# A change to a kernel

A Trainium2 kernel in Tile for eight cores. Each change is traced through the code before it is run; then its result is given, and at the end why.

## The inputs

From the reference program:

~~~python
kernel_name = 'mk_cond_resid_d1_seqx_r2_6301cc'
_drawn_inputs = setup_float32
def setup_float32(seed: int=0):
    np.random.seed(seed)
    _w = jnp.asarray
    def _rec_inputs():
        import jax
        import jax.numpy as jnp
        _rk = jax.random.key(0)
        x = -0.0002928 + 1 * jax.random.normal(jax.random.fold_in(_rk, 1), (8, 512, 512), jnp.float32)
        _lenS = 512 - jax.random.randint(jax.random.fold_in(_rk, 7), (8,), 0, max(1, 512 // 4) + 1, jnp.int32)
        _lenS2 = 512 - jax.random.randint(jax.random.fold_in(_rk, 8), (8,), 0, max(1, 512 // 4) + 1, jnp.int32)
        cond_1024 = 0.0061147 + 1.02565 * jax.random.normal(jax.random.fold_in(_rk, 11), (8, 512), jnp.float32)
        return (x, cond_1024)
    x, cond_1024 = _rec_inputs()
    def _L0_cond_setup():
        import jax, jax.numpy as jnp
        import numpy as np
        D_MODEL = 512
        NUM_HEADS = 16
        HEAD_DIM = D_MODEL // NUM_HEADS
        def _split_heads(t):
            B, S, _ = t.shape
            return t.reshape(B, S, NUM_HEADS, HEAD_DIM).transpose(0, 2, 1, 3)
        key = jax.random.key(0)
        ks = jax.random.split(key, 8)
        B, S = (4, 512)
        scale = 1.0 / np.sqrt(D_MODEL)
        return {'x': jax.random.normal(ks[0], (B, S, D_MODEL), jnp.float32), 'tokens': jax.random.normal(ks[1], (B, 1, D_MODEL), jnp.float32), 'Wq': jax.random.normal(ks[2], (D_MODEL, D_MODEL), jnp.float32) * scale, 'bq': jnp.zeros((D_MODEL,), jnp.float32), 'Wk': jax.random.normal(ks[3], (D_MODEL, D_MODEL), jnp.float32) * scale, 'bk': jnp.zeros((D_MODEL,), jnp.float32), 'Wv': jax.random.normal(ks[4], (D_MODEL, D_MODEL), jnp.float32) * scale, 'bv': jnp.zeros((D_MODEL,), jnp.float32)}
    _L0_cond_all = _L0_cond_setup()
    _L0_cond_in = {k: v for k, v in _L0_cond_all.items() if k in ('Wq', 'bq', 'Wk', 'bk', 'Wv', 'bv')}
    del _L0_cond_all
    return {'x': x, 'cond_1024': cond_1024, 'L0_cond_Wq': _L0_cond_in['Wq'], 'L0_cond_bq': _L0_cond_in['bq'], 'L0_cond_Wk': _L0_cond_in['Wk'], 'L0_cond_bk': _L0_cond_in['bk'], 'L0_cond_Wv': _L0_cond_in['Wv'], 'L0_cond_bv': _L0_cond_in['bv']}
def setup_float32(seed=0):
    import zlib
    import numpy as np
    out = dict(_drawn_inputs(seed))
    spreads = {'L0_cond_bq': (0.0, 0.38), 'L0_cond_bk': (0.0, 0.8), 'L0_cond_bv': (0.0, 0.1)}
    factors = {}
    for name, (base, spread) in spreads.items():
        noise = np.random.default_rng([zlib.crc32(name.encode()), seed]).standard_normal(out[name].shape)
        drawn = base * np.exp(spread * noise) if base else spread * noise
        out[name] = jnp.asarray(drawn.astype(out[name].dtype))
    for name, factor in factors.items():
        out[name] = (out[name] * factor).astype(out[name].dtype)
    return out
def setup_inputs():
    return {k: jnp.asarray(v).astype(jnp.bfloat16) for k, v in setup_float32(0).items()}
~~~

## The kernel

This version passes the check below.

~~~python
import math
import concourse.bass as bass
from concourse import mybir
from concourse.libnrt import (
    PhysicalAddress,
    get_dma_mask_from_physical,
    logical_to_physical_core_id,
)
from concourse.masks import make_identity
BF = mybir.dt.bfloat16
F32 = mybir.dt.float32
ACT = mybir.ActivationFunctionType
ALU = mybir.AluOpType
ENG = mybir.EngineType
R = 8
S = 512
D = 512
H = 16
HD = 32
P = 128
NT = S // P
NG = 4
ARMS = 128
HP = P // 2
HS = S // 2
XW = S + 16
NREC = (NG * NT + 1) * 4
SUM_MIN, SUM_MAX = 1e-30, 1e30
C2 = 2 * P
def input_shard_spec():
    return {}
def _peer(arm, rank):
    lg = arm.logical - arm.logical % 8 + rank
    phys = logical_to_physical_core_id(lg, node_id_4=arm.node_id_4, trn_type="TRN2")
    return PhysicalAddress.from_phys(phys, node_id=arm.node_id_4)
def _mask(arm, src, dst):
    return get_dma_mask_from_physical(_peer(arm, src).phys, _peer(arm, dst).phys)
def kernel(tc, ins, outs):
    nc = tc.nc
    x, cond = ins["x"], ins["cond_1024"]
    wq, wk, wv = ins["L0_cond_Wq"], ins["L0_cond_Wk"], ins["L0_cond_Wv"]
    bq, bv = ins["L0_cond_bq"], ins["L0_cond_bv"]
    ov = outs[0][:, :, :].rearrange("r (t p) d -> p t r d", p=P)
    scale = 1.0 / math.sqrt(HD)
    with (
        tc.sbuf_pool(name="const", bufs=1) as const,
        tc.sbuf_pool(name="work", bufs=3) as work,
        tc.sbuf_pool(name="probs", bufs=1) as probs,
        tc.psum_pool(name="ps_s", bufs=2) as ps_s,
        tc.psum_pool(name="ps_m", bufs=2) as ps_m,
    ):
        recv_a = [const.tile([P, R, 2, C2], BF, name=f"recv_a{k}") for k in range(2)]
        recv_b = [const.tile([P if k < NT - 1 else HP, R, C2], BF, name=f"recv_b{k}") for k in range(NT + 1)]
        xT = const.tile([P, NT, XW], BF, name="xT")
        w0T = [const.tile([P, NT, P], BF, name=f"w0T{k}") for k in range(2)]
        wqT = const.tile([P, NT, D - P], BF, name="wqT")
        wkT = const.tile([P, NT, D - P], BF, name="wkT")
        wvT = const.tile([P, NT, D], BF, name="wvT")
        w0 = const.tile([P, 2, D], BF, name="w0")
        xs = const.tile([P, NT, D], BF, name="xs")
        bvb = const.tile([P, D], BF, name="bvb")
        xb = const.tile([P, NT, D], F32, name="xb")
        xs2 = const.tile([HP, C2], BF, name="xs2")
        xb2 = const.tile([HP, C2], F32, name="xb2")
        bqT = const.tile([P, NT], BF, name="bqT")
        vsb = [const.tile([P, NT, H // 2, HD + 1], BF, name=f"vsb{c}") for c in range(2)]
        ident = const.tile([P, P], BF, name="ident")
        junk = const.tile([P, S], BF, name="junk")
        dummy = const.tile([P, 1], F32, name="dummy")
        recs = const.tile([P, NREC], F32, name="recs")
        in_range = const.tile([P, NREC], F32, name="in_range")
        flags = const.tile([P, R], F32, name="flags")
        xn = const.tile([P, NT, D], BF, name="xn")
        q_all = const.tile([P, NG, S], BF, name="q_all")
        k_all = const.tile([P, NG, S], BF, name="k_all")
        v_all = const.tile([P, NT, H, HD + 1], BF, name="v_all")
        ones = const.tile([P, 1], F32, name="ones")
        unsafe = const.tile([1, 1], mybir.dt.int32, name="unsafe")
        def piece_a(q):
            return recv_a[q // 2][:, 0, q % 2]
        nc.vector.memset(dummy[:], 0.0)
        with tc.manual_schedule(engines={ENG.SP, ENG.Pool, ENG.Activation}):
            nc.sync.dma_start(w0[:, 1], wk[0:P, :])
            nc.scalar.dma_start(w0[:, 0], wq[0:P, :])
            make_identity(nc, ident[:])
            for arm in tc.SwitchCoreId([ENG.SP, ENG.Pool], n=ARMS):
                me = arm.logical % R
                nc.sync.dma_start_transpose(xT[:, :, HS:S], x[me, 0:HS])
                nc.sync.dma_start_transpose(xT[:, :, 0:HS], x[me, HS:])
                nc.gpsimd.dma_start(
                    xT[:, :, S], cond[me].rearrange("(t p) -> p t", p=P), allow_slow_non_contiguous=True
                )
            nc.scalar.activation(dummy[:], dummy[:], ACT.Exp)
            nc.scalar.dma_start(bqT[:], bq[:].rearrange("(t p) -> p t", p=P), allow_slow_non_contiguous=True)
            nc.sync.dma_start_transpose(wkT[:], wk[P:D, :])
            nc.sync.dma_start_transpose(wqT[:], wq[P:D, :])
            nc.sync.dma_start_transpose(wvT[:], wv[:, :])
            for arm in tc.SwitchCoreId([ENG.SP], n=ARMS):
                me = arm.logical % R
                nc.sync.dma_start(xs[:], x[me].rearrange("(t p) d -> p t d", p=P))
                nc.sync.dma_start(xs2[:], x[me, S - HP :, C2:])
            nc.sync.dma_start(bvb[:], bv[:].partition_broadcast(P))
        nc.vector.memset(junk[:], 0.0)
        nc.gpsimd.memset(recs[HP:, NREC - 8 :], 1.0)
        nc.gpsimd.memset(flags[:], float(NREC))
        nc.gpsimd.memset(ones[:], 1.0)
        for c in range(2):
            nc.gpsimd.memset(vsb[c][:, :, :, HD : HD + 1], 1.0)
        for t in range(NT):
            nc.gpsimd.tensor_tensor(xb[:, t], xs[:, t], bvb[:], op=ALU.add)
        nc.gpsimd.tensor_tensor(xb2[:], xs2[:], bvb[0:HP, C2:], op=ALU.add)
        qT = [const.tile([P, S], BF, name=f"qT{g}") for g in range(NG)]
        kT = [const.tile([P, S], BF, name=f"kT{g}") for g in range(NG)]
        where = {}
        def w_cols(n, g):
            if g == 0:
                return w0T[n]
            return (wqT, wkT)[n][:, :, (g - 1) * P : g * P]
        def proj(n, g, half):
            w = w_cols(n, g)
            c0, c1 = (0, HS) if half else (HS, S + (n == 0))
            ps = ps_m.tile([P, HS + 1], F32, name="ps", tag="m")
            for kt in range(NT):
                nc.tensor.matmul(ps[:, 0 : c1 - c0], w[:, kt], xT[:, kt, c0:c1], start=kt == 0, stop=kt == NT - 1)
            ts = slice(half * HS, (half + 1) * HS)
            if n == 0:
                if not half:
                    nc.vector.scalar_tensor_tensor(
                        qb[:, g : g + 1], bqT[:, g : g + 1], 2.0, ps[:, HS : HS + 1], op0=ALU.mult, op1=ALU.add
                    )
                nc.vector.tensor_scalar(qT[g][:, ts], ps[:, 0:HS], qb[:, g : g + 1], None, op0=ALU.add)
            elif g == 0 and not half:
                nc.scalar.copy(kT[g][:, ts], ps[:, 0:HS])
            else:
                nc.vector.tensor_copy(kT[g][:, ts], ps[:, 0:HS])
        def proj_v(t, c):
            c0 = (t * P + HS) % S
            pv = ps_m.tile([P, C2], F32, name="pv", tag="m")
            for kt in range(NT):
                nc.tensor.matmul(
                    pv[:], xT[:, kt, c0 : c0 + P], wvT[:, kt, c * C2 : (c + 1) * C2], start=kt == 0, stop=kt == NT - 1
                )
            nc.vector.tensor_copy(vsb[c][:, t, :, 0:HD], pv[:].rearrange("p (h d) -> p h d", d=HD))
        def block(g, kts, qts):
            return [(4 * g + hh, kts, qts) for hh in range(4)]
        lo2, hi2, all4 = (0, 1), (2, 3), (0, 1, 2, 3)
        banks = [b for kts, qts in ((lo2, lo2), (lo2, hi2), (hi2, lo2), (hi2, hi2)) for b in block(0, kts, qts)]
        for g, qts in ((1, lo2), (1, hi2), (2, lo2), (3, lo2), (2, hi2)):
            banks += block(g, lo2, qts) + block(g, hi2, qts)
        banks += block(3, all4, (2,)) + block(3, all4, (3,))
        tiles = [banks[0:2], banks[2:4], banks[4:6]]
        tiles += [banks[b : b + 3] for b in range(6, len(banks) - 4, 3)]
        tiles += [banks[-4:-1], banks[-1:]]
        sc_of, pt_of = {}, {}
        def scores(i):
            tile = tiles[i]
            if i == len(tiles) - 1:
                sc = ps_m.tile([P, 1, S], F32, name="sl", tag="m")
            else:
                sc = ps_s.tile([P, 3, S], F32, name="s")
            sc_of[i] = sc
            pt_of[i] = probs.tile([P, len(tile), S], BF, name=f"pt{i}")
            for m in range(max(len(kts) for _, kts, _ in tile)):
                for b, (hd, kts, qts) in enumerate(tile):
                    if m >= len(kts):
                        continue
                    r = slice(hd % 4 * HD, (hd % 4 + 1) * HD)
                    n = len(qts) * P
                    nc.tensor.matmul(
                        sc[:, b, m * n : (m + 1) * n],
                        kT[hd // 4][r, kts[m] * P : (kts[m] + 1) * P],
                        qT[hd // 4][r, qts[0] * P : (qts[0] + len(qts)) * P],
                        start=True,
                        stop=True,
                        skip_group_check=True,
                    )
                    for j, q in enumerate(qts):
                        where[hd, kts[m], q] = (i, b, m * n + j * P)
        def exps(i, rows=slice(0, P)):
            n = len(tiles[i])
            if rows == slice(0, P):
                nc.scalar.activation(pt_of[i][:], sc_of[i][:, 0:n], ACT.Exp, scale=scale)
            else:
                dst, src = (
                    a.rearrange("p b (k q) -> p (b k) q", q=P)[:, :, rows] for a in (pt_of[i][:], sc_of[i][:, 0:n])
                )
                nc.scalar.activation(dst, src, ACT.Exp, scale=scale)
        def weigh(*units):
            n = P if units[0][1] is None else HP
            if units[0] in ((NG * NT - 2, None), (NG * NT - 1, 1)):
                acc = ps_s.tile([n, 1, 4, HD + 1], F32, name="acc", tag="s")
            else:
                acc = ps_m.tile([n, len(units), 4, HD + 1], F32, name="acc", tag="m")
            for u, (i, k) in enumerate(units):
                lo = (k or 0) * HP
                for hh in range(4):
                    for kt in range(NT):
                        pt, b, col = where[i // NT * 4 + hh, kt, i % NT]
                        nc.tensor.matmul(
                            acc[:, u, hh],
                            pt_of[pt][:, b, col + lo : col + lo + n],
                            vsb[i // NT // 2][:, kt, 4 * (i // NT % 2) + hh],
                            start=kt == 0,
                            stop=kt == NT - 1,
                            skip_group_check=True,
                        )
            c0 = 4 * (units[0][0] + (units[0][1] or 0))
            rec = recs[0:n, c0 : c0 + 4 * len(units)].rearrange("p (u h o) -> p u h o", h=4, o=1)
            nc.vector.reciprocal(rec, acc[:, :, :, HD : HD + 1])
            tmp = work.tile([n, len(units), 4, HD], F32, name="tmp")
            nc.vector.tensor_tensor(
                tmp[:], acc[:, :, :, 0:HD], rec.broadcast_to([n, len(units), 4, HD]), op=ALU.mult
            )
            for u, (i, k) in enumerate(units):
                g, q = divmod(i, NT)
                cs = slice((g % 2) * P, (g % 2 + 1) * P)
                add = nc.vector if i >= 3 * NT else nc.gpsimd
                if g < 2:
                    parts = [(slice(0, n), piece_a(q), xb[:, q])]
                elif q < NT - 1:
                    parts = [(slice(0, n), recv_b[q][:, 0], xb[:, q])]
                elif k is None:
                    parts = [
                        (slice(j * HP, (j + 1) * HP), recv_b[q + j][:, 0], xb[j * HP : (j + 1) * HP, q]) for j in range(2)
                    ]
                else:
                    parts = [(slice(0, n), recv_b[q + k][:, 0], xb2[:] if k else xb[0:HP, q])]
                for rows, dst, res in parts:
                    if res.shape[1] == D:
                        res = res[:, g * P : (g + 1) * P]
                    else:
                        res = res[:, cs]
                    add.tensor_tensor(dst[:, cs], tmp[rows, u].rearrange("p h d -> p (h d)"), res, op=ALU.add)
        qb = const.tile([P, NG], F32, name="qb")
        with tc.collective(replica_groups=[list(range(R))], shared_outs=[t[:] for t in recv_a + recv_b + [flags]], sems=10) as cc:
            done = cc.sems[8]
            def exchange(*pieces):
                for arm in tc.SwitchCoreId([ENG.Pool, ENG.SP], n=ARMS):
                    me = arm.logical % R
                    if me == 0 and pieces[0][0] == 0:
                        cc.wait_entry_barrier(synchronizes=[t[:] for t in recv_a + recv_b + [flags]])
                    for slot, buf, stores in pieces:
                        if me:
                            to = _peer(arm, 0)
                            cc.remote_dma(
                                buf(me),
                                buf(0),
                                remote_sem=cc.sems[slot],
                                local_sem=done,
                                pid=to.pnc,
                                routing_id=to.rid,
                                dma_engine_mask=_mask(arm, me, 0),
                            )
                        else:
                            n = sum(bin(_mask(arm, r, 0)).count("1") for r in range(1, R))
                            cc.wait_inc(cc.sems[slot], n, acquire=[src for _, src in stores])
                            for dst, src in stores:
                                if dst is None:
                                    continue
                                nc.sync.dma_start(dst, src)
            def send_a(k):
                exchange(
                    (
                        k,
                        lambda r: recv_a[k][:, r].rearrange("p t c -> p (t c)"),
                        [(ov[:, 2 * k + t, :, 0:C2], recv_a[k][:, :, t]) for t in range(2)],
                    )
                )
            def send_b01():
                def piece(q):
                    return 2 + q, lambda r: recv_b[q][:, r], [(ov[:, q, :, C2:D], recv_b[q][:])]
                exchange(piece(0), piece(1))
            def send_b2():
                def half(j):
                    rows = slice(j * HP, (j + 1) * HP)
                    return 4 + j, lambda r: recv_b[2][rows, r], [(ov[rows, 2, :, C2:D], recv_b[2][rows])]
                exchange(half(0), half(1))
            def send_b3(j):
                b = recv_b[3 + j]
                exchange((6 + j, lambda r: b[:, r], [(ov[j * HP : (j + 1) * HP, 3, :, C2:D], b[:])]))
            with tc.manual_schedule(engines={ENG.PE, ENG.Activation, ENG.DVE}):
                def spin(n):
                    warm = ps_m.tile([P, HS], F32, name="warm", tag="m")
                    for _ in range(n):
                        nc.tensor.matmul(warm[:], junk[:, 0:P], junk[:, 0:HS], start=True, stop=True)
                spin(10)
                for n in (1, 0):
                    tp = ps_s.tile([P, NT, P], BF, name="tp", tag="s")
                    for kt in range(NT):
                        nc.tensor.transpose(tp[:, kt], w0[:, n, kt * P : (kt + 1) * P], ident[:])
                    nc.vector.tensor_copy(w0T[n][:], tp[:])
                spin(2)
                proj(1, 0, 0)
                proj(0, 0, 0)
                scores(0)
                exps(0)
                plan = [
                    [(proj, 0, 0, 1)],
                    [(proj, 1, 0, 1)],
                    [(proj, 1, 1, 0)],
                    [(proj, 0, 1, 0)],
                    [(proj, 1, 1, 1), (proj_v, 0, 0)],
                    [(proj, 0, 1, 1), (proj_v, 1, 0)],
                    [(proj_v, 2, 0), (proj_v, 3, 0)],
                    [(proj, 1, 2, 0), (weigh, (0, None))],
                    [(proj, 0, 2, 0), (weigh, (1, None))],
                    [(proj, 1, 2, 1), (weigh, (4, None))],
                    [(proj, 1, 3, 0), (weigh, (5, None)), (send_a, 0)],
                    [(proj, 0, 3, 0), (weigh, (2, None))],
                    [(proj, 1, 3, 1), (weigh, (3, None))],
                    [(proj, 0, 2, 1), (weigh, (6, None))],
                    [(proj_v, 0, 1), (weigh, (7, None)), (send_a, 1)],
                    [(proj_v, 1, 1), (proj, 0, 3, 1)],
                    [(proj_v, 2, 1), (proj_v, 3, 1)],
                    [(weigh, (8, None), (9, None))],
                    [(weigh, (12, None), (13, None)), (send_b01,)],
                    [(spin, 4)],
                ]
                n = len(tiles)
                for w, fill in enumerate(plan):
                    scores(w + 1)
                    exps(w + 1)
                    for f, *a in fill:
                        f(*a)
                scores(n - 2)
                weigh((10, None), (11, None))
                scores(n - 1)
                for rows in (slice(0, HP), slice(HP, P)):
                    for i in (n - 2, n - 1):
                        exps(i, rows)
                weigh((14, None))
                send_b2()
                for k in range(2):
                    weigh((15, k))
                    send_b3(k)
            nc.vector.tensor_scalar(in_range[:], recs[:], 1.0 / SUM_MAX, 1.0 / SUM_MIN, op0=ALU.max, op1=ALU.min)
            nc.vector.scalar_tensor_tensor(
                in_range[:], in_range[:], 1.0, recs[:], op0=ALU.mult, op1=ALU.is_equal, accum_out=flags[:, 0:1]
            )
            exchange((9, lambda r: flags[:, r : r + 1], [(None, flags[:])]))
            for arm in tc.SwitchCoreId([ENG.Pool], n=ARMS):
                me = arm.logical % R
                if me:
                    cc.wait_inc(
                        done,
                        9 * bin(_mask(arm, me, 0)).count("1"),
                        acquire_for_writing=[t[:, 0] for t in recv_a + recv_b],
                        block_collective=True,
                    )
        total = ps_m.tile([1, R], F32, name="total", tag="m")
        nc.tensor.matmul(total[:], ones[:], flags[:], start=True, stop=True)
        count = work.tile([1, 1], F32, name="count")
        nc.vector.tensor_reduce(count[:], total[:], axis=mybir.AxisListType.X, op=ALU.add)
        nc.vector.tensor_scalar(unsafe[:], count[:], float(R * P * NREC), None, op0=ALU.not_equal)
        redo = nc.values_load(unsafe[0:1, 0:1], min_val=0, max_val=1)
        with tc.If(redo > 0):
            nc.gpsimd.memset(v_all[:, :, :, HD : HD + 1], 1.0)
            with tc.For_i(0, R, 1) as b:
                nc.gpsimd.dma_start(xn[:], x[bass.ds(b, 1)].rearrange("o (t p) d -> p (o t) d", p=P))
                nc.gpsimd.dma_start(
                    xT[:, :, S : S + 1],
                    cond[bass.ds(b, 1)].rearrange("o (t p) -> p t o", p=P),
                    allow_slow_non_contiguous=True,
                )
                with tc.For_i(0, NT, 1) as t:
                    ts = bass.ds(t * P, P)
                    xt = ps_m.tile([P, NT, P], BF, name="xt", tag="m")
                    for kt in range(NT):
                        nc.tensor.transpose(xt[:, kt], xn[:, bass.ds(t, 1), kt * P : (kt + 1) * P], ident[:])
                    nc.vector.tensor_copy(xT[:, :, ts], xt[:])
                    va = ps_m.tile([P, D], F32, name="va", tag="m")
                    for kt in range(NT):
                        nc.tensor.matmul(va[:], xT[:, kt, ts], wvT[:, kt], start=kt == 0, stop=kt == NT - 1)
                    nc.vector.tensor_copy(
                        v_all[:, bass.ds(t, 1), :, 0:HD], va[:].rearrange("p (o h d) -> p o h d", o=1, d=HD)
                    )
                pb = ps_m.tile([P, NG], F32, name="pb", tag="m")
                for g in range(NG):
                    for kt in range(NT):
                        nc.tensor.matmul(
                            pb[:, g : g + 1], w_cols(0, g)[:, kt], xT[:, kt, S : S + 1], start=kt == 0, stop=kt == NT - 1
                        )
                nc.vector.scalar_tensor_tensor(qb[:], bqT[:], 2.0, pb[:], op0=ALU.mult, op1=ALU.add)
                for g in range(NG):
                    for n in range(2):
                        ps = ps_m.tile([P, S], F32, name="ps", tag="m")
                        for kt in range(NT):
                            nc.tensor.matmul(ps[:], w_cols(n, g)[:, kt], xT[:, kt, 0:S], start=kt == 0, stop=kt == NT - 1)
                        if n == 0:
                            nc.vector.tensor_scalar(q_all[:, g], ps[:], qb[:, g : g + 1], None, op0=ALU.add)
                        else:
                            nc.vector.tensor_copy(k_all[:, g], ps[:])
                with tc.For_i(0, NT, 1) as q, tc.For_i(0, NG, 1) as g:
                    row = work.tile([P, P], BF, name="row")
                    res = work.tile([P, P], F32, name="res")
                    gs, g1, q1 = bass.ds(g * P, P), bass.ds(g, 1), bass.ds(q, 1)
                    nc.vector.tensor_tensor(res[:], xn[:, q1, gs], bvb[:, gs], op=ALU.add)
                    for hh in range(4):
                        r = slice(hh * HD, (hh + 1) * HD)
                        sc = ps_s.tile([P, S], F32, name="sc", tag="s")
                        qh = work.tile([HD, P], BF, name="qh")
                        kh = work.tile([HD, S], BF, name="kh")
                        nc.vector.tensor_copy(qh[:], q_all[r, g1, bass.ds(q * P, P)].rearrange("p o c -> p (o c)"))
                        nc.gpsimd.tensor_copy(kh[:], k_all[r, g1, :].rearrange("p o c -> p (o c)"))
                        nc.tensor.matmul(sc[:], qh[:], kh[:], start=True, stop=True)
                        peak = work.tile([P, 1], F32, name="peak")
                        nc.vector.tensor_reduce(peak[:], sc[:], axis=mybir.AxisListType.X, op=ALU.max)
                        nc.vector.tensor_scalar(peak[:], peak[:], -scale, None, op0=ALU.mult)
                        pr = work.tile([P, S], BF, name="pr")
                        nc.scalar.activation(pr[:], sc[:], ACT.Exp, bias=peak[:], scale=scale)
                        prt = ps_m.tile([P, NT, P], BF, name="prt", tag="m")
                        for kt in range(NT):
                            nc.tensor.transpose(prt[:, kt], pr[:, kt * P : (kt + 1) * P], ident[:])
                        prs = work.tile([P, NT, P], BF, name="prs")
                        nc.vector.tensor_copy(prs[:], prt[:])
                        av = ps_m.tile([P, HD + 1], F32, name="av", tag="m")
                        for kt in range(NT):
                            nc.tensor.matmul(
                                av[:], prs[:, kt], v_all[:, kt, bass.ds(g * 4 + hh, 1)], start=kt == 0, stop=kt == NT - 1
                            )
                        inv = work.tile([P, 1], F32, name="inv")
                        nc.vector.reciprocal(inv[:], av[:, HD : HD + 1])
                        nc.vector.scalar_tensor_tensor(
                            row[:, r], av[:, 0:HD], inv[:], res[:, r], op0=ALU.mult, op1=ALU.add
                        )
                    nc.gpsimd.dma_start(
                        outs[0][bass.ds(b, 1), bass.ds(q * P, P), gs].rearrange("o p d -> p (o d)"), row[:]
                    )
~~~

## The check

Each version is built for the chip and then run in the instruction-level simulator with its race detector on. The run must end, and the outputs must be finite and agree with the reference within bounds. A version can fail by a data race, a semaphore race, a deadlock, NaN or inf, wrong values, a read of memory that it has not written, or a refusal by the build. The simulator fills memory that was never written with NaN and refuses most reads of bytes that still belong to an earlier tile. Tile gives a tile its slot at its first write; tiles of one tag take their slots in the order in which the code first writes them, while other ready work may be reordered; a deadlock over slots is found when the kernel is built.

## Change 1, to the kernel above

~~~diff
--- before.py
+++ after.py
@@ -46,7 +46,7 @@
         tc.sbuf_pool(name="const", bufs=1) as const,
         tc.sbuf_pool(name="work", bufs=3) as work,
         tc.sbuf_pool(name="probs", bufs=1) as probs,
-        tc.psum_pool(name="ps_s", bufs=2) as ps_s,
+        tc.psum_pool(name="ps_s", bufs=3) as ps_s,
         tc.psum_pool(name="ps_m", bufs=2) as ps_m,
     ):
         recv_a = [const.tile([P, R, 2, C2], BF, name=f"recv_a{k}") for k in range(2)]
@@ -118,19 +118,20 @@
             return (wqT, wkT)[n][:, :, (g - 1) * P : g * P]
         def proj(n, g, half):
             w = w_cols(n, g)
-            c0, c1 = (0, HS) if half else (HS, S + (n == 0))
+            c0, c1 = (0, HS) if half else (HS, S + (n == 0 and g > 0))
             ps = ps_m.tile([P, HS + 1], F32, name="ps", tag="m")
             for kt in range(NT):
                 nc.tensor.matmul(ps[:, 0 : c1 - c0], w[:, kt], xT[:, kt, c0:c1], start=kt == 0, stop=kt == NT - 1)
             ts = slice(half * HS, (half + 1) * HS)
             if n == 0:
-                if not half:
+                if g and not half:
                     nc.vector.scalar_tensor_tensor(
                         qb[:, g : g + 1], bqT[:, g : g + 1], 2.0, ps[:, HS : HS + 1], op0=ALU.mult, op1=ALU.add
                     )
-                nc.vector.tensor_scalar(qT[g][:, ts], ps[:, 0:HS], qb[:, g : g + 1], None, op0=ALU.add)
-            elif g == 0 and not half:
-                nc.scalar.copy(kT[g][:, ts], ps[:, 0:HS])
+                if g == 0 and not half:
+                    nc.scalar.activation(qT[g][:, ts], ps[:, 0:HS], ACT.Identity, bias=qb[:, g : g + 1])
+                else:
+                    nc.vector.tensor_scalar(qT[g][:, ts], ps[:, 0:HS], qb[:, g : g + 1], None, op0=ALU.add)
             else:
                 nc.vector.tensor_copy(kT[g][:, ts], ps[:, 0:HS])
         def proj_v(t, c):
@@ -141,56 +142,40 @@
                     pv[:], xT[:, kt, c0 : c0 + P], wvT[:, kt, c * C2 : (c + 1) * C2], start=kt == 0, stop=kt == NT - 1
                 )
             nc.vector.tensor_copy(vsb[c][:, t, :, 0:HD], pv[:].rearrange("p (h d) -> p h d", d=HD))
-        def block(g, kts, qts):
-            return [(4 * g + hh, kts, qts) for hh in range(4)]
         lo2, hi2, all4 = (0, 1), (2, 3), (0, 1, 2, 3)
-        banks = [b for kts, qts in ((lo2, lo2), (lo2, hi2), (hi2, lo2), (hi2, hi2)) for b in block(0, kts, qts)]
+        blocks = [(0, lo2, lo2), (0, lo2, hi2), (0, hi2, lo2), (0, hi2, hi2)]
         for g, qts in ((1, lo2), (1, hi2), (2, lo2), (3, lo2), (2, hi2)):
-            banks += block(g, lo2, qts) + block(g, hi2, qts)
-        banks += block(3, all4, (2,)) + block(3, all4, (3,))
-        tiles = [banks[0:2], banks[2:4], banks[4:6]]
-        tiles += [banks[b : b + 3] for b in range(6, len(banks) - 4, 3)]
-        tiles += [banks[-4:-1], banks[-1:]]
-        sc_of, pt_of = {}, {}
-        def scores(i):
-            tile = tiles[i]
-            if i == len(tiles) - 1:
-                sc = ps_m.tile([P, 1, S], F32, name="sl", tag="m")
-            else:
-                sc = ps_s.tile([P, 3, S], F32, name="s")
-            sc_of[i] = sc
-            pt_of[i] = probs.tile([P, len(tile), S], BF, name=f"pt{i}")
-            for m in range(max(len(kts) for _, kts, _ in tile)):
-                for b, (hd, kts, qts) in enumerate(tile):
-                    if m >= len(kts):
-                        continue
-                    r = slice(hd % 4 * HD, (hd % 4 + 1) * HD)
-                    n = len(qts) * P
+            blocks += [(g, lo2, qts), (g, hi2, qts)]
+        blocks += [(3, all4, (2,)), (3, all4, (3,))]
+        def scores(w):
+            g, kts, qts = blocks[w]
+            n = len(qts) * P
+            sc = [ps_s.tile([P, 2, S], F32, name="s") for _ in range(2)]
+            pt = [probs.tile([P, 2, S], BF, name=f"pt{w}_{j}") for j in range(2)]
+            for m, kt in enumerate(kts):
+                for hh in range(4):
+                    r = slice(hh * HD, (hh + 1) * HD)
                     nc.tensor.matmul(
-                        sc[:, b, m * n : (m + 1) * n],
-                        kT[hd // 4][r, kts[m] * P : (kts[m] + 1) * P],
-                        qT[hd // 4][r, qts[0] * P : (qts[0] + len(qts)) * P],
+                        sc[hh // 2][:, hh % 2, m * n : (m + 1) * n],
+                        kT[g][r, kt * P : (kt + 1) * P],
+                        qT[g][r, qts[0] * P : qts[0] * P + n],
                         start=True,
                         stop=True,
                         skip_group_check=True,
                     )
                     for j, q in enumerate(qts):
-                        where[hd, kts[m], q] = (i, b, m * n + j * P)
-        def exps(i, rows=slice(0, P)):
-            n = len(tiles[i])
-            if rows == slice(0, P):
-                nc.scalar.activation(pt_of[i][:], sc_of[i][:, 0:n], ACT.Exp, scale=scale)
-            else:
-                dst, src = (
-                    a.rearrange("p b (k q) -> p (b k) q", q=P)[:, :, rows] for a in (pt_of[i][:], sc_of[i][:, 0:n])
-                )
-                nc.scalar.activation(dst, src, ACT.Exp, scale=scale)
+                        where[4 * g + hh, kt, q] = (pt[hh // 2], hh % 2, m * n + j * P)
+            if w < len(blocks) - 1:
+                for j in range(2):
+                    nc.scalar.activation(pt[j][:], sc[j][:], ACT.Exp, scale=scale)
+                return
+            for qs in (slice(0, HP), slice(HP, P)):
+                for j in range(2):
+                    dst, src = (a[:].rearrange("p b (k q) -> p (b k) q", q=P)[:, :, qs] for a in (pt[j], sc[j]))
+                    nc.scalar.activation(dst, src, ACT.Exp, scale=scale)
         def weigh(*units):
             n = P if units[0][1] is None else HP
-            if units[0] in ((NG * NT - 2, None), (NG * NT - 1, 1)):
-                acc = ps_s.tile([n, 1, 4, HD + 1], F32, name="acc", tag="s")
-            else:
-                acc = ps_m.tile([n, len(units), 4, HD + 1], F32, name="acc", tag="m")
+            acc = ps_m.tile([n, len(units), 4, HD + 1], F32, name="acc", tag="m")
             for u, (i, k) in enumerate(units):
                 lo = (k or 0) * HP
                 for hh in range(4):
@@ -198,7 +183,7 @@
                         pt, b, col = where[i // NT * 4 + hh, kt, i % NT]
                         nc.tensor.matmul(
                             acc[:, u, hh],
-                            pt_of[pt][:, b, col + lo : col + lo + n],
+                            pt[:, b, col + lo : col + lo + n],
                             vsb[i // NT // 2][:, kt, 4 * (i // NT % 2) + hh],
                             start=kt == 0,
                             stop=kt == NT - 1,
@@ -289,50 +274,37 @@
                     for kt in range(NT):
                         nc.tensor.transpose(tp[:, kt], w0[:, n, kt * P : (kt + 1) * P], ident[:])
                     nc.vector.tensor_copy(w0T[n][:], tp[:])
+                pb = ps_m.tile([P, 1], F32, name="pb", tag="m")
+                for kt in range(NT):
+                    nc.tensor.matmul(pb[:], w0T[0][:, kt], xT[:, kt, S : S + 1], start=kt == 0, stop=kt == NT - 1)
+                nc.vector.scalar_tensor_tensor(qb[:, 0:1], bqT[:, 0:1], 2.0, pb[:], op0=ALU.mult, op1=ALU.add)
                 spin(2)
                 proj(1, 0, 0)
                 proj(0, 0, 0)
                 scores(0)
-                exps(0)
+                proj(0, 0, 1)
+                proj(1, 0, 1)
                 plan = [
-                    [(proj, 0, 0, 1)],
-                    [(proj, 1, 0, 1)],
-                    [(proj, 1, 1, 0)],
-                    [(proj, 0, 1, 0)],
-                    [(proj, 1, 1, 1), (proj_v, 0, 0)],
-                    [(proj, 0, 1, 1), (proj_v, 1, 0)],
-                    [(proj_v, 2, 0), (proj_v, 3, 0)],
-                    [(proj, 1, 2, 0), (weigh, (0, None))],
-                    [(proj, 0, 2, 0), (weigh, (1, None))],
-                    [(proj, 1, 2, 1), (weigh, (4, None))],
-                    [(proj, 1, 3, 0), (weigh, (5, None)), (send_a, 0)],
-                    [(proj, 0, 3, 0), (weigh, (2, None))],
-                    [(proj, 1, 3, 1), (weigh, (3, None))],
-                    [(proj, 0, 2, 1), (weigh, (6, None))],
-                    [(proj_v, 0, 1), (weigh, (7, None)), (send_a, 1)],
-                    [(proj_v, 1, 1), (proj, 0, 3, 1)],
-                    [(proj_v, 2, 1), (proj_v, 3, 1)],
-                    [(weigh, (8, None), (9, None))],
+                    [(proj, 1, 1, 0), (proj, 0, 1, 0)],
+                    [(proj, 1, 1, 1), (proj, 0, 3, 1)],
+                    [(proj, 0, 1, 1), (proj_v, 0, 0)],
+                    [(proj_v, 1, 0), (proj_v, 2, 0)],
+                    [(proj_v, 3, 0), (proj_v, 0, 1)],
+                    [(proj, 1, 2, 0), (proj, 0, 2, 0), (weigh, (0, None))],
+                    [(proj, 1, 2, 1), (weigh, (1, None)), (weigh, (4, None))],
+                    [(proj, 1, 3, 0), (proj, 0, 3, 0), (weigh, (5, None)), (send_a, 0)],
+                    [(proj, 1, 3, 1), (weigh, (2, None), (3, None))],
+                    [(proj, 0, 2, 1), (weigh, (6, None), (7, None)), (send_a, 1)],
+                    [(proj_v, 1, 1), (proj_v, 2, 1)],
+                    [(proj_v, 3, 1), (weigh, (8, None), (9, None))],
                     [(weigh, (12, None), (13, None)), (send_b01,)],
-                    [(spin, 4)],
+                    [(weigh, (10, None), (11, None))],
+                    [(weigh, (14, None)), (send_b2,), (weigh, (15, 0)), (send_b3, 0), (weigh, (15, 1)), (send_b3, 1)],
                 ]
-                n = len(tiles)
                 for w, fill in enumerate(plan):
                     scores(w + 1)
-                    exps(w + 1)
                     for f, *a in fill:
                         f(*a)
-                scores(n - 2)
-                weigh((10, None), (11, None))
-                scores(n - 1)
-                for rows in (slice(0, HP), slice(HP, P)):
-                    for i in (n - 2, n - 1):
-                        exps(i, rows)
-                weigh((14, None))
-                send_b2()
-                for k in range(2):
-                    weigh((15, k))
-                    send_b3(k)
             nc.vector.tensor_scalar(in_range[:], recs[:], 1.0 / SUM_MAX, 1.0 / SUM_MIN, op0=ALU.max, op1=ALU.min)
             nc.vector.scalar_tensor_tensor(
                 in_range[:], in_range[:], 1.0, recs[:], op0=ALU.mult, op1=ALU.is_equal, accum_out=flags[:, 0:1]
~~~

### Trace

1. Hunks in order.
 - `ps_s` goes to `bufs=3`; tag "s", PSUM.
 - `proj` for g=0 no longer takes the conditioning column or writes `qb[:, 0:1]`; `qT[0]`'s first half moves to ScalarE; `kT[0]`'s first half moves to VectorE.
 - `banks`/`tiles` become 16 `blocks`; `scores(w)` owns two [P,2,S] PSUM tiles and two SBUF tiles `pt{w}_{j}`, and issues its own exps.
 - `where` now stores the tile itself.
 - `weigh` always takes its `acc` from tag "m".
 - A new `pb` tile computes `qb[:, 0:1]` early.
 - `plan` is rewritten with 15 rows, and the tail is folded into it.

2. PSUM space. Before: `[P, 3, S]` fp32 is 3 banks, two slots, so 6, plus 2 for tag "m". After: `[P, 2, S]` is 2 banks, three slots, so 6, plus 2. The eight banks are exactly filled. The other tag "s" tiles fit: `tp` is 4·128·2 = 1024 B and `sc` is 2048 B. In tag "m", the largest `acc` is 2·4·33·4 = 1056 B and `pb` is 4 B. SBUF: 64 banks of 1024 B before, 32 tiles of 2048 B now, so 64 KiB both times.

3. Slots: can `scores(w+1)` block for ever? `scores(0)` takes two of the three slots once the two `tp` tiles are copied out. `scores(1)` puts its first tile in the third slot, and its second needs the slot of block 0's `sc[0]`, freed by block 0's first exp. That exp was issued on ScalarE before `scores(1)`, and its matmuls are already behind on PE. A middle trip, w=8, has the same shape. At w=15 the second tile needs block 14's first exp, also already issued. Nothing waits on a later instruction.

4. Bank sharing by row tiles. The matmul writes `sc[hh // 2][:, hh % 2, ...]`, so heads 0 to 3 use four different banks, and the second `m` of a head returns to the same bank with the same rows. The Trainium skill warns that different row tiles of TensorE may not write one bank at once; here each row tile has its own bank.

5. Column arithmetic. With two k tiles and two q tiles n=256, so columns run 0..511. For blocks 14 and 15 n=128 and m runs 0..3, again 512. `where` receives `m * n + j * P`: block 5, second k tile, q=1 gives 256+128 = 384. The split exp of block 15 views [P,2,512] as (b k)=8 by q=128, and slices 64 columns; both operands have the same shape. Every `where` key is produced: groups 0, 1 and 2 have both k halves by both q halves, group 3 has q 0,1 in blocks 10 and 11 and q 2 and 3 in blocks 14 and 15.

6. New operands. `nc.scalar.activation(qT[g][:, ts], ps[:, 0:HS], ACT.Identity, bias=qb[:, g : g + 1])` reads PSUM and writes bf16 SBUF with a [P,1] fp32 bias, which ScalarE takes. `qb[:, 0:1]` is written from `pb` and `bqT` before `proj(0, 0, 0)`, and its source column `xT[:, kt, S]` is loaded by the `cond` DMA. `qb` itself is bound before the collective opens, so the name exists.

7. Who writes each `qb` column before each read? The only remaining writers in this phase are the `pb` line for column 0 and, in `proj`, the block under `if g and not half:`, that is `proj(0, g, 0)`. The reader `nc.vector.tensor_scalar(qT[g][:, ts], ps[:, 0:HS], qb[:, g : g + 1], None, op0=ALU.add)` runs in both halves.
 - g=0: written before `proj(0,0,0)`; `proj(0,0,1)` follows. Good.
 - g=1: `proj(0,1,0)` in row 0, `proj(0,1,1)` in row 2. Good.
 - g=2: `proj(0,2,0)` in row 5, `proj(0,2,1)` in row 9. Good.
 - g=3: row 1 is `[(proj, 1, 1, 1), (proj, 0, 3, 1)]`, while `(proj, 0, 3, 0)` stands in row 7.

8. Follow g=3. In row 1, half=1 gives c0,c1 = 0,256; the bias write is skipped because `not half` is false; VectorE then adds `qb[:, 3:4]`. At that point only columns 0 and 1 have been written. The old plan had `(proj, 0, 3, 0)` in row 11 and `(proj, 0, 3, 1)` in row 15, so the order was reversed by this change.

9. Can anything else have filled column 3? No memset of `qb` exists. The later whole-tile write `nc.vector.scalar_tensor_tensor(qb[:], ...)` sits in the redo branch, after the main phase. `qb` is the only tile of its tag in `const`, so the tile does not inherit a used slot of its own tag. Could scheduling move the writer ahead? Writer and reader are both VectorE, which is under `tc.manual_schedule`, and a read traced before a write is ordered before it. The read therefore meets unwritten bytes on every schedule and on every core. The NaN fill would enter `qT[3][:, 256:512]`, and from there block 14's and block 15's scores.

10. Remaining plan rows. `scores(8)` in row 7 has its group 2 halves from row 5; `scores(9)` in row 8 has `kT[2]`'s second half from row 6; `scores(10)` in row 9 follows row 7; `scores(11)` follows row 8; `scores(12)` in row 11 follows `proj(0,2,1)` of row 9. V: `vsb[0]` is complete in row 4, ahead of row 5's first `weigh`; `vsb[1]` in row 11, ahead of the `weigh` in the same row. Sends: `send_a(0)` follows units 0, 1, 4, 5; `send_a(1)` follows 2, 3, 6, 7; `send_b01` follows 8, 9, 12, 13; `send_b2` follows 10, 11, 14. The slot order and the wait counts of the collective are unchanged.

11. Weighing. Space, slots, banks and sends close. One fault stands and is certain: `proj(0, 3, 1)` reads `qb[:, 3:4]` six rows before `proj(0, 3, 0)` writes it. The read of never-written SBUF comes first; NaN in `qT[3]` would be its consequence, so a report as NaN is the nearest alternative. The forecast is a failure by a read of unwritten memory.

Verdict before the run: it reads memory that it has not written, or goes out of bounds (chance of passing: 3 in 100).

### Result

The version read memory that it had not written, or went out of bounds.

~~~text
concourse.bass_interp.WorkerFailure: Worker process crashed during simulation: 1 (exit code 1), 2 (exit code 1), 3 (exit code 1), 4 (exit code 1), 5 (exit code 1), 6 (exit code 1), 7 (exit code 1), 8 (exit code 1)
Worker 1 raised RuntimeError: Attempt to read data for sbuf tensor qb_820 (id: 48) accessed memory that's uninitialized
(The other workers' errors are in this exception's `raised`, and on stderr.)
~~~

## Trying a fix

Steps 7 to 9 found this fault: the uninitialized tensor `qb_820` is `qb`, and its column 3 is read by `(proj, 0, 3, 1)` in row 1 of `plan`. The repair must place that call after row 7 and before `scores(14)` in row 13; row 10 serves.

~~~diff
--- before.py
+++ after.py
@@ -287,5 +287,5 @@
                 plan = [
                     [(proj, 1, 1, 0), (proj, 0, 1, 0)],
-                    [(proj, 1, 1, 1), (proj, 0, 3, 1)],
+                    [(proj, 1, 1, 1)],
                     [(proj, 0, 1, 1), (proj_v, 0, 0)],
                     [(proj_v, 1, 0), (proj_v, 2, 0)],
@@ -296,5 +296,5 @@
                     [(proj, 1, 3, 1), (weigh, (2, None), (3, None))],
                     [(proj, 0, 2, 1), (weigh, (6, None), (7, None)), (send_a, 1)],
-                    [(proj_v, 1, 1), (proj_v, 2, 1)],
+                    [(proj_v, 1, 1), (proj_v, 2, 1), (proj, 0, 3, 1)],
                     [(proj_v, 3, 1), (weigh, (8, None), (9, None))],
                     [(weigh, (12, None), (13, None)), (send_b01,)],
~~~

Row 7 writes `qb[:, 3:4]` before row 10 reads it, and `qT[3]`'s second half is complete before block 14 uses it. Tile count and PSUM total stay the same; the moved `ps` takes a tag "m" slot that the preceding VectorE copy frees. The hidden risk is a second fault in the new slot order or the ScalarE bias read; a recount of the scores, V and weigh rows finds none, so a pass is likely. Chance of passing: 90 in 100.

The patched version passed the check.

The pass confirms that the patch cures the fault; only the simulator ran it, not a chip. No hunk of the change was tested alone. It gives up the early place of `(proj, 0, 3, 1)`. "must place that call after row 7" is too strong: moving `(proj, 0, 3, 0)` ahead of row 1's call would also serve. With two tag "m" slots, the moved `ps` waits for the copy of `proj_v(1, 1)`, not the preceding one.

## Why change 1 failed

The deciding rule comes from the code and the message: a column must be written before it is read. Before the change, the old `plan` kept it by running `(proj, 0, 3, 0)` in row 11, four rows ahead of `(proj, 0, 3, 1)`. A chip would be harmed (not run): leftover bytes would bias `qT[3][:, 256:512]`, which `proj(0, 3, 0)` does not recompute. Only row sums outside the safe range start the `redo` branch.

The trace in hindsight. The forecast was right. Steps 7 and 8 decided it, by listing for each group which row writes the `qb` column and which row reads it. Step 9 closed the other possible writers.

One sentence of step 7 is too broad: the quoted `tensor_scalar` does not run for g = 0 with `half` = 0, where the new `nc.scalar.activation` reads `qb[:, 0:1]` as its bias. That column is written before it, so the verdict does not change.

The result settles the doubt in step 11 between a report of unwritten memory and NaN. It also bears out "on every core" as far as workers 1 to 8 all crashed, though only worker 1's text is printed. No step rested on left-out lines. The patched version kept the slots, banks, sends and other `plan` calls of steps 2 to 6 and 10 and passed, so no second fault showed there.

To carry over. When a reordered work list calls a helper whose one variant writes a shared column under a guard and whose other variant only reads it, check for each index that the writing call comes first in the new list.
